# A change to a kernel

A Trainium2 kernel in Tile for eight cores. Each change is traced through the code before it is run; then its result is given, and at the end why.

## The reference

~~~python
import numpy as np
import jax
import jax.numpy as jnp
def _softmax(x, axis=-1):
    return jax.nn.softmax(x, axis=axis)
def _gelu(x):
    return jax.nn.gelu(x, approximate=True)
def _silu(x):
    return jax.nn.silu(x)
def _sigmoid(x):
    return jax.nn.sigmoid(x)
def _layernorm(x, axis=-1, eps=1e-05):
    m = jnp.mean(x, axis=axis, keepdims=True)
    v = jnp.var(x, axis=axis, keepdims=True)
    return (x - m) / jnp.sqrt(v + eps)
def _scatter_add(tgt, idx, src, axis=0):
    return tgt.at[idx].add(src)
def _segment_sum(src, seg, n):
    return jax.ops.segment_sum(src, seg, n)
kernel_name = 'mk_adj_preln_d1_adj_r2_d87f23'
def setup_float32(seed: int=0):
    np.random.seed(seed)
    _w = jnp.asarray
    def _rec_inputs():
        import jax
        import jax.numpy as jnp
        _gk = jax.random.key(0)
        x = -0.0002928 + 1 * jax.random.normal(jax.random.fold_in(_gk, 1), (4096, 512), jnp.float32)
        _a = jax.random.bernoulli(jax.random.fold_in(_gk, 2), 0.000976562, (4096, 4096))
        _a = jnp.logical_or(_a, jnp.swapaxes(_a, -1, -2))
        _a = jnp.logical_or(_a, jnp.eye(4096, dtype=bool))
        _af = _a.astype(jnp.float32)
        adj = _af
        return (x, adj)
    x, adj = _rec_inputs()
    def _L0_gnn_setup():
        import jax, jax.numpy as jnp
        import numpy as np
        import math
        SENT_DIM = 512
        N_SENT = 2048
        key = jax.random.key(0)
        ks = jax.random.split(key, 8)
        D = SENT_DIM
        s = 1.0 / math.sqrt(D)
        return {'sent_embed': jax.random.normal(ks[0], (N_SENT, D), dtype=jnp.float32), 'adj_tensor': jax.random.randint(ks[1], (N_SENT, N_SENT), 0, 2).astype(jnp.float32), 'W_q': jax.random.uniform(ks[2], (D, D), jnp.float32, -s, s), 'b_q': jax.random.uniform(ks[3], (D,), jnp.float32, -s, s), 'W_k': jax.random.uniform(ks[4], (D, D), jnp.float32, -s, s), 'b_k': jax.random.uniform(ks[5], (D,), jnp.float32, -s, s), 'W_v': jax.random.uniform(ks[6], (D, D), jnp.float32, -s, s), 'b_v': jax.random.uniform(ks[7], (D,), jnp.float32, -s, s)}
    _L0_gnn_all = _L0_gnn_setup()
    _L0_gnn_in = {k: v for k, v in _L0_gnn_all.items() if k in ('W_q', 'b_q', 'W_k', 'b_k', 'W_v', 'b_v')}
    del _L0_gnn_all
    return {'x': x, 'adj': adj, 'L0_gnn_W_q': _L0_gnn_in['W_q'], 'L0_gnn_b_q': _L0_gnn_in['b_q'], 'L0_gnn_W_k': _L0_gnn_in['W_k'], 'L0_gnn_b_k': _L0_gnn_in['b_k'], 'L0_gnn_W_v': _L0_gnn_in['W_v'], 'L0_gnn_b_v': _L0_gnn_in['b_v']}
def reference_float32(x, adj, L0_gnn_W_q, L0_gnn_b_q, L0_gnn_W_k, L0_gnn_b_k, L0_gnn_W_v, L0_gnn_b_v):
    import jax
    import jax.numpy as jnp
    def _L0_gnn_ref(sent_embed, adj_tensor, W_q, b_q, W_k, b_k, W_v, b_v):
        import jax, jax.numpy as jnp
        import numpy as np
        import math
        SENT_DIM = 512
        N_SENT = 2048
        q = sent_embed @ W_q.T + b_q
        k = sent_embed @ W_k.T + b_k
        v = sent_embed @ W_v.T + b_v
        scale = 1.0 / math.sqrt(sent_embed.shape[-1])
        z = scale * (q @ k.T)
        spare_z = z * adj_tensor
        spare_z = jnp.where(spare_z == 0.0, jnp.asarray(-10000.0, spare_z.dtype), spare_z)
        attn = jax.nn.softmax(spare_z, axis=1)
        out = attn @ v
        return jax.nn.relu(out)
    h = jnp.maximum(_layernorm(x, axis=-1), 0.0)
    x = x + _L0_gnn_ref(h, adj, L0_gnn_W_q, L0_gnn_b_q, L0_gnn_W_k, L0_gnn_b_k, L0_gnn_W_v, L0_gnn_b_v)
    return x
_drawn_inputs = setup_float32
def setup_float32(seed=0):
    import zlib
    import numpy as np
    out = dict(_drawn_inputs(seed))
    spreads = {}
    factors = {'L0_gnn_W_q': 5.579,
     'L0_gnn_b_q': 8.0,
     'L0_gnn_W_k': 5.623,
     'L0_gnn_b_k': 8.0,
     'L0_gnn_b_v': 3.31}
    for name, (base, spread) in spreads.items():
        noise = np.random.default_rng([zlib.crc32(name.encode()), seed]).standard_normal(out[name].shape)
        drawn = base * np.exp(spread * noise) if base else spread * noise
        out[name] = jnp.asarray(drawn.astype(out[name].dtype))
    for name, factor in factors.items():
        out[name] = (out[name] * factor).astype(out[name].dtype)
    return out
def setup_inputs():
    return {k: jnp.asarray(v).astype(jnp.bfloat16) for k, v in setup_float32(0).items()}
def reference(**inputs):
    out = reference_float32(**{k: v.astype(jnp.float32) for k, v in inputs.items()})
    return jax.tree.map(lambda v: v.astype(jnp.bfloat16), out)
~~~

## The kernel

This version passes the check below.

~~~python
import math
from concourse import mybir
import concourse.bass as bass
from concourse.masks import make_identity
A = mybir.AluOpType
F = mybir.ActivationFunctionType
BF = mybir.dt.bfloat16
F32 = mybir.dt.float32
G = [list(range(8))]
U = 1.0e4
def input_shard_spec():
    return {
        "x": (("core_a", "core_b", "hbm"), None),
        "adj": (("core_a", "core_b", "hbm"), None),
    }
def kernel(tc, ins, outs):
    nc = tc.nc
    P = 128
    D = 512
    x, adj = ins["x"], ins["adj"]
    Wq, Wk, Wv = ins["L0_gnn_W_q"], ins["L0_gnn_W_k"], ins["L0_gnn_W_v"]
    bq, bk, bv = ins["L0_gnn_b_q"], ins["L0_gnn_b_k"], ins["L0_gnn_b_v"]
    out = outs[0]
    psc = 1.0 / math.sqrt(D) / U
    with (
        tc.sbuf_pool(name="c", bufs=1) as cp,
        tc.sbuf_pool(name="w", bufs=2) as wp,
        tc.psum_pool(name="pz", bufs=2) as pz,
        tc.psum_pool(name="po", bufs=2) as po,
        tc.psum_pool(name="pm", bufs=2) as pm,
    ):
        xin = cp.tile([P, 4, D], BF, name="xin")
        for n in range(4):
            eng = nc.sync if n % 2 == 0 else nc.scalar
            eng.dma_start(out=xin[:, n, :], in_=x[n * P : (n + 1) * P, :])
        wk = cp.tile([P, 4, D], BF, name="wk")
        wq = cp.tile([P, 4, D], BF, name="wq")
        wv = cp.tile([P, 4, D], BF, name="wv")
        nc.scalar.dma_start(out=wq[:], in_=Wq.rearrange("(c p) d -> p c d", p=P))
        nc.sync.dma_start(out=wk[:], in_=Wk.rearrange("(c p) d -> p c d", p=P))
        bs = cp.tile([8, P], BF, name="bs")
        nc.scalar.dma_start(out=bs[0:4, :], in_=bq[:].rearrange("(c p) -> c p", p=P))
        nc.scalar.dma_start(out=bs[4:8, :], in_=bk[:].rearrange("(c p) -> c p", p=P))
        nc.sync.dma_start(out=wv[:], in_=Wv.rearrange("(c p) d -> p c d", p=P))
        bvb = cp.tile([P, D], BF, name="bvb")
        nc.scalar.dma_start(out=bvb[:], in_=bv[:].unsqueeze(0).to_broadcast([P, D]))
        adjs = []
        for q in range(4):
            a_ = cp.tile([P, 8, D], BF, name=f"adj{q}")
            nc.sync.dma_start(out=a_[:].rearrange("p r n -> p (r n)"), in_=adj[q * P : (q + 1) * P, :])
            adjs.append(a_)
        idn = cp.tile([P, P], BF, name="idn")
        make_identity(nc, idn[:])
        eps = cp.tile([P, 1], F32, name="eps")
        nc.vector.memset(eps[:], 1e-5)
        hT = cp.tile([P, 4, D], BF, name="hT")
        kT = [cp.tile([P, 8, 4, P], BF, name=f"kT{n}") for n in range(4)]
        for n in range(4):
            st = wp.tile([P, 6], F32, name="st")
            nc.vector.bn_stats(out=st[:], in_=xin[:, n, :])
            mv = wp.tile([P, 2], F32, name="mv")
            nc.vector.bn_aggr(out=mv[:], in_=st[:])
            sd = wp.tile([P, 1], F32, name="sd")
            nc.scalar.activation(out=sd[:], in_=mv[:, 1:2], func=F.Sqrt, bias=eps[:])
            rs = wp.tile([P, 1], F32, name="rs")
            nc.vector.reciprocal(out=rs[:], in_=sd[:])
            xn = wp.tile([P, D], BF, name="xn")
            nc.vector.tensor_scalar(out=xn[:], in0=xin[:, n, :], scalar1=mv[:, 0:1], scalar2=rs[:], op0=A.subtract, op1=A.mult)
            pt = pm.tile([P, 4, P], BF, name="pt", tag="pm")
            for c in range(4):
                nc.tensor.transpose(pt[:, c, :], xn[:, c * P : (c + 1) * P], idn[:])
            nc.scalar.activation(out=hT[:, :, n * P : (n + 1) * P], in_=pt[:], func=F.Relu)
        with tc.collective(replica_groups=G, shared_outs=[k[:] for k in kT], sems=4) as cc:
            for n in range(4):
                inc = cc.remote_dma_broadcast_einops(kT[n][:], hT[:, :, n * P : (n + 1) * P], remote_sem=cc.sems[n], repeat="R p c f -> S p R c f")
            for n in range(4):
                cc.wait_inc(cc.sems[n], inc, acquire=[kT[n][:]])
        bpt = pm.tile([P, 8], BF, name="bpt", tag="pm")
        nc.tensor.transpose(bpt[:], bs[:], idn[0:8, 0:8])
        bT = cp.tile([P, 8], BF, name="bT")
        nc.vector.tensor_copy(out=bT[:], in_=bpt[:])
        M = cp.tile([P, 4, D], BF, name="M")
        for dc in range(4):
            mp = pm.tile([P, D], F32, name="mp", tag="pm")
            for ec in range(4):
                nc.tensor.matmul(mp[:], wq[:, ec, dc * P : (dc + 1) * P], wk[:, ec, :], start=ec == 0, stop=ec == 3)
            nc.scalar.activation(out=M[:, dc, :], in_=mp[:], func=F.Copy)
        vp = pm.tile([P, 16], F32, name="vp", tag="pm")
        for dc in range(4):
            for ec in range(4):
                nc.tensor.matmul(vp[:, dc : dc + 1], wk[:, ec, dc * P : (dc + 1) * P], bT[:, ec : ec + 1], start=ec == 0, stop=ec == 3)
            for ec in range(4):
                nc.tensor.matmul(vp[:, 4 + dc : 5 + dc], wq[:, ec, dc * P : (dc + 1) * P], bT[:, 4 + ec : 5 + ec], start=ec == 0, stop=ec == 3)
        bqb = cp.tile([P, 4, P], BF, name="bqb")
        nc.vector.tensor_copy(out=bqb[:], in_=bT[:, 0:4].unsqueeze(2).to_broadcast([P, 4, P]))
        for ec in range(4):
            nc.tensor.matmul(vp[:, 8:9], bqb[:, ec, :], bT[:, 4 + ec : 5 + ec], start=ec == 0, stop=ec == 3)
        pb = cp.tile([P, 4], F32, name="pb")
        nc.vector.tensor_scalar(out=pb[:], in0=vp[:, 0:4], scalar1=psc, scalar2=None, op0=A.mult)
        gT = cp.tile([P, 4], BF, name="gT")
        nc.vector.tensor_copy(out=gT[:], in_=vp[:, 4:8])
        bb = cp.tile([P, 1], F32, name="bb")
        nc.vector.tensor_copy(out=bb[:], in_=vp[:, 8:9])
        pT = cp.tile([P, 4, D], BF, name="pT", tag="wq")
        for c in range(4):
            pp = pm.tile([P, D], F32, name="pp", tag="pm")
            for dc in range(4):
                nc.tensor.matmul(pp[:], M[:, dc, c * P : (c + 1) * P], hT[:, dc, :], start=dc == 0, stop=dc == 3)
            nc.scalar.activation(out=pT[:, c, :], in_=pp[:], func=F.Identity, bias=pb[:, c : c + 1], scale=psc)
        cps = pm.tile([P, 4], F32, name="cps", tag="pm")
        for q in range(4):
            for dc in range(4):
                nc.tensor.matmul(cps[:, q : q + 1], hT[:, dc, q * P : (q + 1) * P], gT[:, dc : dc + 1], start=dc == 0, stop=dc == 3)
        cq = cp.tile([P, 4], F32, name="cq")
        nc.vector.tensor_scalar(out=cq[:], in0=cps[:], scalar1=bb[:], scalar2=psc, op0=A.add, op1=A.mult)
        wvT = cp.tile([P, 4, D], BF, name="wvT", tag="wk")
        for dc in range(4):
            wpt = pm.tile([P, D], BF, name="wpt", tag="pm")
            for ec in range(4):
                nc.tensor.transpose(wpt[:, ec * P : (ec + 1) * P], wv[:, ec, dc * P : (dc + 1) * P], idn[:])
            nc.scalar.activation(out=wvT[:, dc, :], in_=wpt[:], func=F.Copy)
        vs = cp.tile([P, 4, D], BF, name="vs", tag="wv")
        vall = [cp.tile([P, 8, D], BF, name=f"va{i}") for i in range(4)]
        for u in range(2):
            for s in range(2):
                vps = pm.tile([P, D], F32, name="vps", tag="pm")
                for dc in range(4):
                    nc.tensor.matmul(vps[:], hT[:, dc, 256 * u + s : 256 * u + 256 : 2], wvT[:, dc, :], start=dc == 0, stop=dc == 3)
                nc.vector.tensor_tensor(out=vs[:, 2 * u + s, :], in0=vps[:], in1=bvb[:], op=A.add)
        with tc.collective(replica_groups=G, shared_outs=[k[:] for k in vall], sems=4) as cc:
            for n in range(4):
                inc = cc.remote_dma_broadcast_einops(vall[n][:], vs[:, n, :], remote_sem=cc.sems[n], repeat="R p f -> S p R f")
            for n in range(4):
                cc.wait_inc(cc.sems[n], inc, acquire=[vall[n][:]])
        def scores(q):
            t = wp.tile([P, 8, D], F32, name="t")
            mx = wp.tile([P, 4], F32, name="mx")
            for n in range(4):
                z = pz.tile([P, 2, 4, P], F32, name="z")
                for hf in range(2):
                    for c in range(4):
                        nc.tensor.matmul(z[:, hf, :, :], pT[:, c, q * P : (q + 1) * P], kT[n][:, 4 * hf : 4 * hf + 4, c, :], start=c == 0, stop=c == 3)
                tn = t[:, :, n * P : (n + 1) * P]
                nc.vector.scalar_tensor_tensor(out=tn, in0=z[:].rearrange("p h r n -> p (h r) n"), scalar=cq[:, q : q + 1], in1=adjs[q][:, :, n * P : (n + 1) * P], op0=A.add, op1=A.mult)
                ab = wp.tile([P, 8, P], BF, name="ab")
                nc.scalar.activation(out=ab[:], in_=tn, func=F.Abs)
                nc.scalar.activation(out=ab[:], in_=ab[:], func=F.Exp, scale=-1e30)
                nc.vector.tensor_tensor_reduce(out=tn, in0=tn, in1=ab[:], scale=1.0, scalar=-3e38, op0=A.subtract, op1=A.max, accum_out=mx[:, n : n + 1])
            nb = wp.tile([P, 1], F32, name="nb")
            nc.vector.tensor_reduce(out=nb[:], in_=mx[:], op=A.max, axis=mybir.AxisListType.X)
            nc.vector.tensor_scalar(out=nb[:], in0=nb[:], scalar1=-U, scalar2=None, op0=A.mult)
            pr = cp.tile([P, 4, 16, 64], BF, name="pr")
            tv = t[:].rearrange("p r n -> p (r n)").rearrange("p (k a j) -> p a k j", a=4, j=64)
            sm = wp.tile([P, 2], F32, name="sm")
            for hf in range(2):
                nc.scalar.activation(out=pr[:, 2 * hf : 2 * hf + 2, :, :], in_=tv[:, 2 * hf : 2 * hf + 2, :, :], func=F.Exp, bias=nb[:], scale=U, accum_out=sm[:, hf : hf + 1])
            rv = wp.tile([P, 1], F32, name="rv")
            nc.vector.tensor_tensor(out=rv[:], in0=sm[:, 0:1], in1=sm[:, 1:2], op=A.add)
            nc.vector.reciprocal(out=rv[:], in_=rv[:])
            X = cp.tile([P, 4, 16, 64], BF, name="X")
            for a in range(4):
                for b in range(4):
                    nc.sync.dma_start(out=X[32 * a : 32 * a + 32, b, :, :], in_=pr[32 * b : 32 * b + 32, a, :, :])
            PT = wp.tile([P, 16, 4, 32], F32, name="PT")
            for b in range(4):
                nc.vector.transpose(out=PT[:, :, b, :], in_=X[:, b, :, :].bitcast(F32))
            return PT, rv
        def values(q, PT, rv):
            o = po.tile([P, D], F32, name="o")
            w = PT[:].rearrange("p k b q -> p k (b q)").bitcast(BF)
            i = 0
            for us in range(4):
                u, s = us // 2, us % 2
                for r in range(8):
                    nc.tensor.matmul(o[:], w[:, 2 * r + u, s::2], vall[us][:, r, :], start=i == 0, stop=i == 31)
                    i += 1
            ob = cp.tile([P, D], F32, name="ob")
            nc.scalar.activation(out=ob[:], in_=o[:], func=F.Relu, scale=rv[:])
            og = wp.tile([P, D], BF, name="og")
            nc.vector.tensor_tensor(out=og[:], in0=ob[:], in1=xin[:, q, :], op=A.add)
            oa = cp.tile([P, 8, D], BF, name="oa")
            with tc.collective(replica_groups=G, shared_outs=[oa[:]], sems=1) as cc:
                inc = cc.remote_dma_broadcast_einops(oa[:], og[:], remote_sem=cc.sems[0], repeat="R p f -> S p R f")
                cc.wait_inc(cc.sems[0], inc, acquire=[oa[:]])
            nc.sync.dma_start(out=out.rearrange("(r n p) d -> n p r d", r=8, n=4)[q], in_=oa[:])
        res = {}
        res[0] = scores(0)
        res[1] = scores(1)
        for q in range(4):
            values(q, *res[q])
            if q + 2 < 4:
                res[q + 2] = scores(q + 2)
~~~

## The check

Each version is built for the chip and then run in the instruction-level simulator with its race detector on. The run must end, and the outputs must be finite and agree with the reference within bounds. A version can fail by a data race, a semaphore race, a deadlock, NaN or inf, wrong values, a read of memory that it has not written, or a refusal by the build. The simulator fills memory that was never written with NaN and refuses most reads of bytes that still belong to an earlier tile. Tile gives a tile its slot at its first write; tiles of one tag take their slots in the order in which the code first writes them, while other ready work may be reordered; a deadlock over slots is found when the kernel is built.

## Change 1, to the kernel above

~~~diff
--- before.py
+++ after.py
@@ -9,10 +9,8 @@
 G = [list(range(8))]
 U = 1.0e4
 def input_shard_spec():
-    return {
-        "x": (("core_a", "core_b", "hbm"), None),
-        "adj": (("core_a", "core_b", "hbm"), None),
-    }
+    ranks = ("core_a", "core_b", "hbm")
+    return {"x": (ranks, None), "adj": (ranks, None), "L0_gnn_W_k": (None, ranks)}
 def kernel(tc, ins, outs):
     nc = tc.nc
     P = 128
@@ -22,32 +20,39 @@
     bq, bk, bv = ins["L0_gnn_b_q"], ins["L0_gnn_b_k"], ins["L0_gnn_b_v"]
     out = outs[0]
     psc = 1.0 / math.sqrt(D) / U
+    def after(inst, first):
+        tc.add_manual_dep(
+            inst.ins,
+            first.ins.name,
+            mybir.DependencyInfo(mybir.DependencyClass.Sync, mybir.DependencyReason.DATA),
+            reason="DMA queue order",
+        )
     with (
         tc.sbuf_pool(name="c", bufs=1) as cp,
         tc.sbuf_pool(name="w", bufs=2) as wp,
-        tc.psum_pool(name="pz", bufs=2) as pz,
+        tc.psum_pool(name="pz", bufs=3) as pz,
         tc.psum_pool(name="po", bufs=2) as po,
-        tc.psum_pool(name="pm", bufs=2) as pm,
     ):
+        nc.scalar.preload_act_table(F.Sqrt)
         xin = cp.tile([P, 4, D], BF, name="xin")
         for n in range(4):
-            eng = nc.sync if n % 2 == 0 else nc.scalar
-            eng.dma_start(out=xin[:, n, :], in_=x[n * P : (n + 1) * P, :])
-        wk = cp.tile([P, 4, D], BF, name="wk")
+            nc.sync.dma_start(out=xin[:, n, :], in_=x[n * P : (n + 1) * P, :])
         wq = cp.tile([P, 4, D], BF, name="wq")
+        wk = cp.tile([P, 4, P], BF, name="wk")
+        bT = cp.tile([P, 8], BF, name="bT")
         wv = cp.tile([P, 4, D], BF, name="wv")
-        nc.scalar.dma_start(out=wq[:], in_=Wq.rearrange("(c p) d -> p c d", p=P))
-        nc.sync.dma_start(out=wk[:], in_=Wk.rearrange("(c p) d -> p c d", p=P))
-        bs = cp.tile([8, P], BF, name="bs")
-        nc.scalar.dma_start(out=bs[0:4, :], in_=bq[:].rearrange("(c p) -> c p", p=P))
-        nc.scalar.dma_start(out=bs[4:8, :], in_=bk[:].rearrange("(c p) -> c p", p=P))
+        nc.scalar.dma_start(out=wq[:], in_=Wq.rearrange("(p c) d -> p c d", c=4))
+        for i in range(2):
+            nc.scalar.dma_start(out=wk[:, :, 64 * i : 64 * i + 64], in_=Wk.rearrange("(p c) d -> p c d", c=4))
+        nc.scalar.dma_start(out=bT[:, 0:4], in_=bq[:].rearrange("(p c) -> p c", c=4))
+        nc.scalar.dma_start(out=bT[:, 4:8], in_=bk[:].rearrange("(p c) -> p c", c=4))
         nc.sync.dma_start(out=wv[:], in_=Wv.rearrange("(c p) d -> p c d", p=P))
         bvb = cp.tile([P, D], BF, name="bvb")
         nc.scalar.dma_start(out=bvb[:], in_=bv[:].unsqueeze(0).to_broadcast([P, D]))
-        adjs = []
-        for q in range(4):
+        adjs, adjd = [], []
+        for q in range(3):
             a_ = cp.tile([P, 8, D], BF, name=f"adj{q}")
-            nc.sync.dma_start(out=a_[:].rearrange("p r n -> p (r n)"), in_=adj[q * P : (q + 1) * P, :])
+            adjd.append(nc.sync.dma_start(out=a_[:].rearrange("p r n -> p (r n)"), in_=adj[q * P : (q + 1) * P, :]))
             adjs.append(a_)
         idn = cp.tile([P, P], BF, name="idn")
         make_identity(nc, idn[:])
@@ -55,6 +60,8 @@
         nc.vector.memset(eps[:], 1e-5)
         hT = cp.tile([P, 4, D], BF, name="hT")
         kT = [cp.tile([P, 8, 4, P], BF, name=f"kT{n}") for n in range(4)]
+        mg = cp.tile([P, 8, 258], BF, name="mg")
+        relus = []
         for n in range(4):
             st = wp.tile([P, 6], F32, name="st")
             nc.vector.bn_stats(out=st[:], in_=xin[:, n, :])
@@ -66,127 +73,172 @@
             nc.vector.reciprocal(out=rs[:], in_=sd[:])
             xn = wp.tile([P, D], BF, name="xn")
             nc.vector.tensor_scalar(out=xn[:], in0=xin[:, n, :], scalar1=mv[:, 0:1], scalar2=rs[:], op0=A.subtract, op1=A.mult)
-            pt = pm.tile([P, 4, P], BF, name="pt", tag="pm")
+            pt = pz.tile([P, 4, P], BF, name="pt", tag="z")
             for c in range(4):
                 nc.tensor.transpose(pt[:, c, :], xn[:, c * P : (c + 1) * P], idn[:])
-            nc.scalar.activation(out=hT[:, :, n * P : (n + 1) * P], in_=pt[:], func=F.Relu)
-        with tc.collective(replica_groups=G, shared_outs=[k[:] for k in kT], sems=4) as cc:
-            for n in range(4):
-                inc = cc.remote_dma_broadcast_einops(kT[n][:], hT[:, :, n * P : (n + 1) * P], remote_sem=cc.sems[n], repeat="R p c f -> S p R c f")
-            for n in range(4):
-                cc.wait_inc(cc.sems[n], inc, acquire=[kT[n][:]])
-        bpt = pm.tile([P, 8], BF, name="bpt", tag="pm")
-        nc.tensor.transpose(bpt[:], bs[:], idn[0:8, 0:8])
-        bT = cp.tile([P, 8], BF, name="bT")
-        nc.vector.tensor_copy(out=bT[:], in_=bpt[:])
-        M = cp.tile([P, 4, D], BF, name="M")
-        for dc in range(4):
-            mp = pm.tile([P, D], F32, name="mp", tag="pm")
-            for ec in range(4):
-                nc.tensor.matmul(mp[:], wq[:, ec, dc * P : (dc + 1) * P], wk[:, ec, :], start=ec == 0, stop=ec == 3)
-            nc.scalar.activation(out=M[:, dc, :], in_=mp[:], func=F.Copy)
-        vp = pm.tile([P, 16], F32, name="vp", tag="pm")
+            relus.append(nc.scalar.activation(out=hT[:, :, n * P : (n + 1) * P], in_=pt[:], func=F.Relu))
+        tc.keep_in_program_order(nc.scalar.preload_act_table(F.Exp))
+        ms = cp.tile([P, 258], BF, name="ms")
+        mp = po.tile([P, 4, 64], F32, name="mp", tag="o")
         for dc in range(4):
             for ec in range(4):
-                nc.tensor.matmul(vp[:, dc : dc + 1], wk[:, ec, dc * P : (dc + 1) * P], bT[:, ec : ec + 1], start=ec == 0, stop=ec == 3)
+                nc.tensor.matmul(mp[:, dc, :], wq[:, ec, dc * P : (dc + 1) * P], wk[:, ec, 0:64], start=ec == 0, stop=ec == 3)
+        vp = po.tile([P, 16], F32, name="vp", tag="o")
+        for ec in range(4):
+            nc.tensor.matmul(vp[:, 0:1], wk[:, ec, :], bT[:, ec : ec + 1], start=ec == 0, stop=ec == 3)
+        nc.scalar.activation(out=ms[:, 0:256], in_=mp[:].rearrange("p c d -> p (c d)"), func=F.Copy)
+        nc.scalar.activation(out=ms[:, 256:258].bitcast(F32), in_=vp[:, 0:1], func=F.Copy, scale=psc)
+        with tc.collective(replica_groups=G, shared_outs=[mg[:]] + [k[:] for k in kT], sems=5) as cc:
+            inc = cc.remote_dma_broadcast_einops(mg[:], ms[:], remote_sem=cc.sems[4], repeat="R p f -> S p R f")
+            for n in range(4):
+                inc = cc.remote_dma_broadcast_einops(kT[n][:], hT[:, :, n * P : (n + 1) * P], remote_sem=cc.sems[n], repeat="R p c f -> S p R c f")
+            cc.wait_inc(cc.sems[4], inc, acquire=[mg[:]])
+            for n in range(4):
+                cc.wait_inc(cc.sems[n], inc, acquire=[kT[n][:]])
+        after(adjd[0], relus[0])
+        after(adjd[1], relus[1])
+        after(adjd[2], relus[3])
+        wvT = cp.tile([P, 4, D], BF, name="wvT")
+        for dc in range(4):
+            wpt = pz.tile([P, D], BF, name="wpt", tag="z")
+            for ec in range(4):
+                nc.tensor.transpose(wpt[:, ec * P : (ec + 1) * P], wv[:, ec, dc * P : (dc + 1) * P], idn[:])
+            nc.vector.tensor_copy(out=wvT[:, dc, :], in_=wpt[:])
+        vs = cp.tile([P, 4, D], BF, name="vs", tag="wv")
+        vall = [cp.tile([P, 8, D], BF, name=f"va{i}") for i in range(4)]
+        for u in range(2):
+            for s in range(2):
+                vps = pz.tile([P, D], F32, name="vps", tag="z")
+                for dc in range(4):
+                    nc.tensor.matmul(vps[:], hT[:, dc, 256 * u + s : 256 * u + 256 : 2], wvT[:, dc, :], start=dc == 0, stop=dc == 3)
+                nc.vector.tensor_tensor(out=vs[:, 2 * u + s, :], in0=vps[:], in1=bvb[:], op=A.add)
+        for dc in range(4):
             for ec in range(4):
                 nc.tensor.matmul(vp[:, 4 + dc : 5 + dc], wq[:, ec, dc * P : (dc + 1) * P], bT[:, 4 + ec : 5 + ec], start=ec == 0, stop=ec == 3)
         bqb = cp.tile([P, 4, P], BF, name="bqb")
         nc.vector.tensor_copy(out=bqb[:], in_=bT[:, 0:4].unsqueeze(2).to_broadcast([P, 4, P]))
         for ec in range(4):
             nc.tensor.matmul(vp[:, 8:9], bqb[:, ec, :], bT[:, 4 + ec : 5 + ec], start=ec == 0, stop=ec == 3)
-        pb = cp.tile([P, 4], F32, name="pb")
-        nc.vector.tensor_scalar(out=pb[:], in0=vp[:, 0:4], scalar1=psc, scalar2=None, op0=A.mult)
         gT = cp.tile([P, 4], BF, name="gT")
         nc.vector.tensor_copy(out=gT[:], in_=vp[:, 4:8])
         bb = cp.tile([P, 1], F32, name="bb")
         nc.vector.tensor_copy(out=bb[:], in_=vp[:, 8:9])
-        pT = cp.tile([P, 4, D], BF, name="pT", tag="wq")
-        for c in range(4):
-            pp = pm.tile([P, D], F32, name="pp", tag="pm")
-            for dc in range(4):
-                nc.tensor.matmul(pp[:], M[:, dc, c * P : (c + 1) * P], hT[:, dc, :], start=dc == 0, stop=dc == 3)
-            nc.scalar.activation(out=pT[:, c, :], in_=pp[:], func=F.Identity, bias=pb[:, c : c + 1], scale=psc)
-        cps = pm.tile([P, 4], F32, name="cps", tag="pm")
+        cps = po.tile([P, 4], F32, name="cps", tag="o")
         for q in range(4):
             for dc in range(4):
                 nc.tensor.matmul(cps[:, q : q + 1], hT[:, dc, q * P : (q + 1) * P], gT[:, dc : dc + 1], start=dc == 0, stop=dc == 3)
         cq = cp.tile([P, 4], F32, name="cq")
         nc.vector.tensor_scalar(out=cq[:], in0=cps[:], scalar1=bb[:], scalar2=psc, op0=A.add, op1=A.mult)
-        wvT = cp.tile([P, 4, D], BF, name="wvT", tag="wk")
-        for dc in range(4):
-            wpt = pm.tile([P, D], BF, name="wpt", tag="pm")
-            for ec in range(4):
-                nc.tensor.transpose(wpt[:, ec * P : (ec + 1) * P], wv[:, ec, dc * P : (dc + 1) * P], idn[:])
-            nc.scalar.activation(out=wvT[:, dc, :], in_=wpt[:], func=F.Copy)
-        vs = cp.tile([P, 4, D], BF, name="vs", tag="wv")
-        vall = [cp.tile([P, 8, D], BF, name=f"va{i}") for i in range(4)]
-        for u in range(2):
-            for s in range(2):
-                vps = pm.tile([P, D], F32, name="vps", tag="pm")
-                for dc in range(4):
-                    nc.tensor.matmul(vps[:], hT[:, dc, 256 * u + s : 256 * u + 256 : 2], wvT[:, dc, :], start=dc == 0, stop=dc == 3)
-                nc.vector.tensor_tensor(out=vs[:, 2 * u + s, :], in0=vps[:], in1=bvb[:], op=A.add)
-        with tc.collective(replica_groups=G, shared_outs=[k[:] for k in vall], sems=4) as cc:
-            for n in range(4):
-                inc = cc.remote_dma_broadcast_einops(vall[n][:], vs[:, n, :], remote_sem=cc.sems[n], repeat="R p f -> S p R f")
-            for n in range(4):
-                cc.wait_inc(cc.sems[n], inc, acquire=[vall[n][:]])
-        def scores(q):
-            t = wp.tile([P, 8, D], F32, name="t")
-            mx = wp.tile([P, 4], F32, name="mx")
-            for n in range(4):
-                z = pz.tile([P, 2, 4, P], F32, name="z")
-                for hf in range(2):
-                    for c in range(4):
-                        nc.tensor.matmul(z[:, hf, :, :], pT[:, c, q * P : (q + 1) * P], kT[n][:, 4 * hf : 4 * hf + 4, c, :], start=c == 0, stop=c == 3)
-                tn = t[:, :, n * P : (n + 1) * P]
-                nc.vector.scalar_tensor_tensor(out=tn, in0=z[:].rearrange("p h r n -> p (h r) n"), scalar=cq[:, q : q + 1], in1=adjs[q][:, :, n * P : (n + 1) * P], op0=A.add, op1=A.mult)
-                ab = wp.tile([P, 8, P], BF, name="ab")
-                nc.scalar.activation(out=ab[:], in_=tn, func=F.Abs)
-                nc.scalar.activation(out=ab[:], in_=ab[:], func=F.Exp, scale=-1e30)
-                nc.vector.tensor_tensor_reduce(out=tn, in0=tn, in1=ab[:], scale=1.0, scalar=-3e38, op0=A.subtract, op1=A.max, accum_out=mx[:, n : n + 1])
+        pb = cp.tile([P, 4], F32, name="pb")
+        for i in range(2):
+            pi = slice(64 * i, 64 * i + 64)
+            nc.vector.tensor_copy(out=pb[pi, :], in_=mg[:].bitcast(F32)[pi, i::2, 128])
+        M = mg[:, :, 0:256].rearrange("p r (c d) -> p r c d", c=4)
+        M2 = cp.tile([P, 4, D], BF, name="M2", tag="wq")
+        nc.vector.tensor_copy(out=M2[:].rearrange("p c (r d) -> p r c d", d=64), in_=M)
+        pT = cp.tile([P, 4, D], BF, name="pT")
+        for c in range(4):
+            pp = po.tile([P, D], F32, name="pp", tag="o")
+            for dc in range(4):
+                nc.tensor.matmul(pp[:], M2[:, dc, c * P : (c + 1) * P], hT[:, dc, :], start=dc == 0, stop=dc == 3)
+            nc.scalar.activation(out=pT[:, c, :], in_=pp[:], func=F.Identity, bias=pb[:, c : c + 1], scale=psc)
+        ts, mxs, pend = {}, {}, []
+        def sub(q, n, ab):
+            tn = ts[q, n]
+            nc.vector.tensor_tensor_reduce(out=tn[:], in0=tn[:], in1=ab[:], scale=1.0, scalar=-3e38, op0=A.subtract, op1=A.max, accum_out=mxs[q][:, n : n + 1])
+        def scores(q, n):
+            if n == 0 and q == 3:
+                a_ = cp.tile([P, 8, D], BF, name="adj3", tag="adj0")
+                nc.sync.dma_start(out=a_[:].rearrange("p r n -> p (r n)"), in_=adj[q * P : (q + 1) * P, :])
+                adjs.append(a_)
+            if q not in mxs:
+                mxs[q] = wp.tile([P, 4], F32, name="mx")
+            t = wp.tile([P, 8, P], F32, name="t", bufs=8)
+            ts[q, n] = t
+            z = pz.tile([P, 2, 4, P], F32, name="z")
+            for hf in range(2):
+                for c in range(4):
+                    nc.tensor.matmul(z[:, hf, :, :], pT[:, c, q * P : (q + 1) * P], kT[n][:, 4 * hf : 4 * hf + 4, c, :], start=c == 0, stop=c == 3)
+            nc.vector.scalar_tensor_tensor(out=t[:], in0=z[:].rearrange("p h r n -> p (h r) n"), scalar=cq[:, q : q + 1], in1=adjs[q][:, :, n * P : (n + 1) * P], op0=A.add, op1=A.mult)
+            ab = wp.tile([P, 8, P], BF, name="ab", bufs=3)
+            nc.scalar.activation(out=ab[:], in_=t[:], func=F.Abs)
+            nc.scalar.activation(out=ab[:], in_=ab[:], func=F.Exp, scale=-1e30)
+            pend.append((q, n, ab))
+            if len(pend) > 1:
+                sub(*pend.pop(0))
+        prs = {}
+        def probs(q):
+            while pend and pend[0][0] == q:
+                sub(*pend.pop(0))
             nb = wp.tile([P, 1], F32, name="nb")
-            nc.vector.tensor_reduce(out=nb[:], in_=mx[:], op=A.max, axis=mybir.AxisListType.X)
+            nc.vector.tensor_reduce(out=nb[:], in_=mxs[q][:], op=A.max, axis=mybir.AxisListType.X)
             nc.vector.tensor_scalar(out=nb[:], in0=nb[:], scalar1=-U, scalar2=None, op0=A.mult)
-            pr = cp.tile([P, 4, 16, 64], BF, name="pr")
-            tv = t[:].rearrange("p r n -> p (r n)").rearrange("p (k a j) -> p a k j", a=4, j=64)
-            sm = wp.tile([P, 2], F32, name="sm")
-            for hf in range(2):
-                nc.scalar.activation(out=pr[:, 2 * hf : 2 * hf + 2, :, :], in_=tv[:, 2 * hf : 2 * hf + 2, :, :], func=F.Exp, bias=nb[:], scale=U, accum_out=sm[:, hf : hf + 1])
-            rv = wp.tile([P, 1], F32, name="rv")
-            nc.vector.tensor_tensor(out=rv[:], in0=sm[:, 0:1], in1=sm[:, 1:2], op=A.add)
+            pr = cp.tile([P, 4, 8, 2, 64], BF, name="pr")
+            sm = wp.tile([P, 4], F32, name="sm")
+            X = cp.tile([P, 4, 16, 64], BF, name="X")
+            for m in range(2):
+                for v in range(2):
+                    n = 2 * v + m
+                    nc.scalar.activation(
+                        out=pr[:, 2 * m : 2 * m + 2, :, v, :].rearrange("p a r j -> p r a j"),
+                        in_=ts[q, n][:].rearrange("p r (a j) -> p r a j", j=64),
+                        func=F.Exp, bias=nb[:], scale=U, accum_out=sm[:, n : n + 1],
+                    )
+                for a in range(2 * m, 2 * m + 2):
+                    for b in range(4):
+                        eng = nc.sync if b % 2 == 0 else nc.gpsimd
+                        eng.dma_start(out=X[32 * a : 32 * a + 32, b, :, :], in_=pr[32 * b : 32 * b + 32, a, :, :, :].rearrange("p r v j -> p (r v) j"))
+            rv = wp.tile([P, 1], F32, name="rv", bufs=4)
+            nc.vector.tensor_reduce(out=rv[:], in_=sm[:], op=A.add, axis=mybir.AxisListType.X)
             nc.vector.reciprocal(out=rv[:], in_=rv[:])
-            X = cp.tile([P, 4, 16, 64], BF, name="X")
-            for a in range(4):
-                for b in range(4):
-                    nc.sync.dma_start(out=X[32 * a : 32 * a + 32, b, :, :], in_=pr[32 * b : 32 * b + 32, a, :, :])
+            prs[q] = (X, rv)
+        def turn(q):
+            X, rv = prs[q]
             PT = wp.tile([P, 16, 4, 32], F32, name="PT")
             for b in range(4):
                 nc.vector.transpose(out=PT[:, :, b, :], in_=X[:, b, :, :].bitcast(F32))
-            return PT, rv
-        def values(q, PT, rv):
-            o = po.tile([P, D], F32, name="o")
+            prs[q] = (PT, rv)
+        def values(q, parts):
+            PT, rv = prs[q]
             w = PT[:].rearrange("p k b q -> p k (b q)").bitcast(BF)
-            i = 0
-            for us in range(4):
-                u, s = us // 2, us % 2
-                for r in range(8):
-                    nc.tensor.matmul(o[:], w[:, 2 * r + u, s::2], vall[us][:, r, :], start=i == 0, stop=i == 31)
-                    i += 1
-            ob = cp.tile([P, D], F32, name="ob")
-            nc.scalar.activation(out=ob[:], in_=o[:], func=F.Relu, scale=rv[:])
-            og = wp.tile([P, D], BF, name="og")
-            nc.vector.tensor_tensor(out=og[:], in0=ob[:], in1=xin[:, q, :], op=A.add)
-            oa = cp.tile([P, 8, D], BF, name="oa")
-            with tc.collective(replica_groups=G, shared_outs=[oa[:]], sems=1) as cc:
-                inc = cc.remote_dma_broadcast_einops(oa[:], og[:], remote_sem=cc.sems[0], repeat="R p f -> S p R f")
-                cc.wait_inc(cc.sems[0], inc, acquire=[oa[:]])
-            nc.sync.dma_start(out=out.rearrange("(r n p) d -> n p r d", r=8, n=4)[q], in_=oa[:])
-        res = {}
-        res[0] = scores(0)
-        res[1] = scores(1)
-        for q in range(4):
-            values(q, *res[q])
-            if q + 2 < 4:
-                res[q + 2] = scores(q + 2)
+            for lo, hi in parts:
+                o = po.tile([P, hi - lo], F32, name="o")
+                i = 0
+                for us in range(4):
+                    u, s = us // 2, us % 2
+                    for r in range(8):
+                        nc.tensor.matmul(o[:], w[:, 2 * r + u, s::2], vall[us][:, r, lo:hi], start=i == 0, stop=i == 31)
+                        i += 1
+                ob = wp.tile([P, hi - lo], BF, name="ob")
+                nc.scalar.activation(out=ob[:], in_=o[:], func=F.Relu, scale=rv[:])
+                og = wp.tile([P, hi - lo], BF, name="og")
+                nc.vector.tensor_tensor(out=og[:], in0=ob[:], in1=xin[:, q, lo:hi], op=A.add)
+                oa = cp.tile([P, 8, hi - lo], BF, name="oa")
+                with tc.collective(replica_groups=G, shared_outs=[oa[:]], sems=1) as cc:
+                    inc = cc.remote_dma_broadcast_einops(oa[:], og[:], remote_sem=cc.sems[0], repeat="R p f -> S p R f")
+                    cc.wait_inc(cc.sems[0], inc, acquire=[oa[:]])
+                nc.sync.dma_start(out=out.rearrange("(r n p) d -> n p r d", r=8, n=4)[q][:, :, lo:hi], in_=oa[:])
+        for q, n in ((0, 0), (1, 0), (0, 1), (1, 1), (0, 2), (0, 3), (1, 2), (1, 3)):
+            scores(q, n)
+        probs(0)
+        with tc.collective(replica_groups=G, shared_outs=[k[:] for k in vall], sems=4) as cc:
+            for n in range(4):
+                inc = cc.remote_dma_broadcast_einops(vall[n][:], vs[:, n, :], remote_sem=cc.sems[n], repeat="R p f -> S p R f")
+            for n in range(4):
+                cc.wait_inc(cc.sems[n], inc, acquire=[vall[n][:]])
+        full = [(0, 512)]
+        for n in range(4):
+            scores(2, n)
+        turn(0)
+        probs(1)
+        values(0, full)
+        for n in range(4):
+            scores(3, n)
+        turn(1)
+        probs(2)
+        values(1, full)
+        turn(2)
+        probs(3)
+        values(2, full)
+        turn(3)
+        values(3, [(0, 256), (256, 384), (384, 512)])
~~~

### Trace

1. Hunks in order.
 - Spec: `L0_gnn_W_k` sharded on columns, so Wk is [512, 64] per core.
 - Setup: `after` adds Sync edges. `pz` goes to 3 bufs and `pm` disappears.
 - Loads: `wq`, `wk`, `bT` use "(p c)"; `wk` is [P,4,128], filled twice; `bs` and `bpt` go. Three adj tiles are preloaded.
 - Front: `ms`/`mg` carry a slice of M plus an fp32 bias. One collective has 5 semaphores. `M2` takes tag "wq"; `pT` and `wvT` get their own slots.
 - Main: `t` is per (q, n) with 8 bufs, `ab` 3, `rv` 4. `sub` is delayed through `pend`; `adj3` takes tag "adj0". `pr` is [P,4,8,2,64]; X DMAs alternate sync and gpsimd. `turn` is split off, the V collective moves later, and `values` takes column parts.

2. PSUM. `z` is 2·4·128·4 = 4096 bytes, two banks; three bufs make six. Tag "o" is at most 2048 bytes, so two bufs make two. The total is 8 of 8. `pt`, `wpt` and `vps` use tag "z"; `mp`, `vp`, `cps` and `pp` use "o". No reader of `pm` remains.

3. Slots of "o". Is there a cycle? `mp` takes one and `vp` the other. `cps` needs `mp` released by the `ms[:, 0:256]` activation, which needs only matmuls. `pp` 0 needs `vp` released by `bb`, traced before it and not dependent on `pp`. `pp` 1 needs `cps` read by `cq`. The chain runs forward.

4. Accumulation in shared banks. `mp[:, dc, :]` runs four complete groups in succession. `vp[:, 0:1]` closes with ec=3 before `vp[:, 4:5]` starts. The Trainium skill's PSUM page says that a first matmul clears bits over the bank but not data, so finished columns survive. The scalar read of `vp[:, 0:1]` and later PE writes are in one tile, so Tile orders them.

5. Contraction layout. wq, wk and both halves of bT all place e = 4p+c at (p, c). For every ec the operands agree, so the sum over (p, ec) covers e from 0 to 511 once. `wv` keeps "(c p)", and its transposes index `wv[:, ec, ...]` into columns ec·128, which agrees.

6. Bias route. The two wk copies make output partition p hold local column p mod 64. The gather puts rank r at `mg[:, r, :]`. For i=0, `i::2` gives r=0,2,4,6 on partitions 0..63; column c is d' = 128c+p, rank 2c. For i=1, ranks 1,3,5,7 on partitions 64..127 give d' = 64(2c+1)+p-64 = 128c+p. Both are right. Row 258 bf16 is 516 bytes and offset 512 is a multiple of 4; bitcast gives index 128 of 129. The scale `psc` is applied once here and once to `pp`, as the affine needs.

7. M2. `mg[:, r, 64c+d]` goes to `M2[:, c, 64r+d]`; for r=7, c=3 columns 448..511. Complete. Slot "wq" is last read by the `vp[:, 4 + dc]` matmuls, traced earlier, so the write waits for them.

8. Raw fp32 travels as bf16 in `ms[:, 256:258]`. Could a low half look like NaN? It may have a NaN bit pattern, but only the remote DMA carries it as bf16 and the sole compute reader bitcasts back. A same-dtype copy moves bytes, so pb stays finite. Whether the simulator checks bytes in a copy is not printed.

9. Collective. The wait on `cc.sems[4]` uses `inc` from the last kT broadcast, not from the mg one. Are these equal? Every broadcast covers the same eight ranks from 128 partitions, but how inc is formed is not printed, so no fault can be derived. Each semaphore gets one broadcast, and mg and all kT are acquired.

10. Manual edges. adjd[0] with relus[0], adjd[1] with relus[1], adjd[2] with relus[3]. Could an edge to a later instruction close a loop? The Relu chain needs xin, eps and idn, none from adj; adj loads need nothing from Relu otherwise. Either direction is acyclic.

11. `t`, 8 slots. The first eight calls are (0,0),(1,0),(0,1),(1,1),(0,2),(0,3),(1,2),(1,3). `scores(2, 0..3)` then needs four. probs(0) frees the four q=0 tiles and slots come from a free pool, so nothing needs probs(1). scores(3, ·) follows probs(1), which frees four more.

12. `pend`. After the eighth call it holds (1,3). probs(0) sees q=1 at the head and all q=0 subs are traced. scores(2,0) emits sub(1,3), before probs(1). scores(3,0) emits sub(2,3), before probs(2). probs(3) drains (3,3). Thus all four mx columns exist before each reduce. `ab` has at most two live of 3. mx(2) is first written after probs(0), and mx(3) after probs(1).

13. Single-buffer tiles. X(1) in probs(1) follows turn(0); X(2) follows turn(1); X(3) follows turn(2). pr(q+1) needs only X(q) DMAs landed. PT(2) follows values(0), PT(3) values(1). adj3 is loaded at scores(3,0), after all readers of adj0.

14. Index of pr. Chunk n=2v+m, inner (a' j), belongs to k=2r+v, a=2m+a'. For n=3: v=1, m=1, a=2,3, offsets 384..511, right. The DMA merges (r v) with steps 128 and 64 into 16 steps of 64, matching X. All four `sm` columns are written. DMAs for m=0 read a=0,1, written by n=0 and 2, both issued earlier in code.

15. SBUF in bytes. c pool: xin, wq, wv, hT, wvT, pT 6·4096=24576; wk, bvb, bqb 3072; adj 24576; kT 32768; vall 32768; mg 4128; ms 544; pr, X, oa 24576; idn 256; bT, eps, gT, bb, cq, pb 192. Sum 147456. w pool: t 32768, ab 6144, PT 16384, xn, ob, og 6144, small 576: 62016. Total 209472 against about 212,800, below the old layout's about 210112.

16. Values. Parts (0,256),(256,384),(384,512) cover 512 columns; `o`, `og` and `oa` use hi-lo consistently. `ob` in bf16 adds one rounding. vall's collective is traced before values(0); vs keeps its slot until then. Plain gpsimd DMAs touch only SBUF, which is legal.

17. Weighing: no step leads to a failure. The riskiest new access is the fp32 bias packed in mg, closed by `mg[:].bitcast(F32)[pi, i::2, 128]` matching rank 2c+i. What remains open is the shared `inc` and unseen builder helpers. The forecast is a pass.

Verdict before the run: it passes the check (chance of passing: 77 in 100).

### Result

The version produced NaN or inf.

~~~text
concourse.bass_interp.WorkerFailure: Worker process crashed during simulation: 6 (exit code 1), 8 (exit code 1)
Worker 6 raised bass_rust.NonfiniteError: ms_208 has 2 nan elements, 0.006056201550387597%
(The other workers' errors are in this exception's `raised`, and on stderr.)
~~~

## Trying a fix

The message counts 2 NaN elements in `ms`; 2 of 128·258 = 33024 bf16 elements is 0.006056 %. Step 8 raised the bit pattern but dismissed it. `ms[:, 256:258].bitcast(F32)` stores an fp32 bias, and the broadcast of `ms[:]` reads its arbitrary low half as bf16, where an all-ones exponent with a nonzero mantissa is NaN. That the check fires at this read is likely. The two filled halves of `wk` repeat each bias on partitions p and p+64, so one bad value gives two elements. The change's bf16 `ms` with the packed bias set it off. A repair must give the broadcast a dtype in which every word is finite. Declaring `ms` and `mg` F32 does so: a packed word's exponent is that of its finite upper bf16. Splitting the bias would round it.

~~~diff
--- before.py
+++ after.py
@@ -61,5 +61,5 @@
         hT = cp.tile([P, 4, D], BF, name="hT")
         kT = [cp.tile([P, 8, 4, P], BF, name=f"kT{n}") for n in range(4)]
-        mg = cp.tile([P, 8, 258], BF, name="mg")
+        mg = cp.tile([P, 8, 129], F32, name="mg")
         relus = []
         for n in range(4):
@@ -79,5 +79,5 @@
             relus.append(nc.scalar.activation(out=hT[:, :, n * P : (n + 1) * P], in_=pt[:], func=F.Relu))
         tc.keep_in_program_order(nc.scalar.preload_act_table(F.Exp))
-        ms = cp.tile([P, 258], BF, name="ms")
+        ms = cp.tile([P, 129], F32, name="ms")
         mp = po.tile([P, 4, 64], F32, name="mp", tag="o")
         for dc in range(4):
@@ -87,6 +87,6 @@
         for ec in range(4):
             nc.tensor.matmul(vp[:, 0:1], wk[:, ec, :], bT[:, ec : ec + 1], start=ec == 0, stop=ec == 3)
-        nc.scalar.activation(out=ms[:, 0:256], in_=mp[:].rearrange("p c d -> p (c d)"), func=F.Copy)
-        nc.scalar.activation(out=ms[:, 256:258].bitcast(F32), in_=vp[:, 0:1], func=F.Copy, scale=psc)
+        nc.scalar.activation(out=ms[:].bitcast(BF)[:, 0:256], in_=mp[:].rearrange("p c d -> p (c d)"), func=F.Copy)
+        nc.scalar.activation(out=ms[:, 128:129], in_=vp[:, 0:1], func=F.Copy, scale=psc)
         with tc.collective(replica_groups=G, shared_outs=[mg[:]] + [k[:] for k in kT], sems=5) as cc:
             inc = cc.remote_dma_broadcast_einops(mg[:], ms[:], remote_sem=cc.sems[4], repeat="R p f -> S p R f")
@@ -133,6 +133,6 @@
         for i in range(2):
             pi = slice(64 * i, 64 * i + 64)
-            nc.vector.tensor_copy(out=pb[pi, :], in_=mg[:].bitcast(F32)[pi, i::2, 128])
-        M = mg[:, :, 0:256].rearrange("p r (c d) -> p r c d", c=4)
+            nc.vector.tensor_copy(out=pb[pi, :], in_=mg[pi, i::2, 128])
+        M = mg[:].bitcast(BF)[:, :, 0:256].rearrange("p r (c d) -> p r c d", c=4)
         M2 = cp.tile([P, 4, D], BF, name="M2", tag="wq")
         nc.vector.tensor_copy(out=M2[:].rearrange("p c (r d) -> p r c d", d=64), in_=M)
~~~

Both tiles keep 516 bytes per row, so space and the broadcast's bytes are unchanged. Words 0 to 127 hold pairs of finite bf16 values and word 128 holds the finite bias, so neither an fp32 read nor a bf16 read of the first 256 elements meets NaN. The new risk is bitcasting whole F32 tiles to bf16 before slicing, close to the printed `PT` use. A fault later in the run, hidden so far, weighs more. A pass remains likely. Chance of passing: 86 in 100.

The patched version passed the check.

The pass confirms that the F32 declaration ends the NaN report; the patched version was not run on a chip. The patch only quiets the check: `ms` and `mg` carry the same 516 bytes a row as before. It adds no order and gives up no part of the change. The try's "A repair must give the broadcast a dtype" is too strong, since bf16 parts of the bias, each finite, would serve too. Its "Splitting the bias would round it" holds for two parts; three bf16 parts have room for the 24 significant bits of an fp32 value.

## Why change 1 failed

The message's percentage shows the deciding rule at work: `ms` was tested for finiteness as 33024 bf16 elements, the dtype in which it was declared and in which the broadcast reads it. The message does not tell those two apart. Before the change the bias stayed in F32 tiles, `vp` and `pb`.

On a chip the DMA moves bytes, since the Trainium skill's DMA page makes the cast a case of differing dtypes and both ends here are BF, and the reader bitcasts back to fp32, so only the checker objects.

The trace in hindsight. Step 8 reached the place and granted that a half "may have a NaN bit pattern", then closed on "A same-dtype copy moves bytes". That argument serves the chip and leaves the check open; the statement that byte checking is not printed was no closing line. The check lists NaN or inf as a failure, and the code gives the odds: 64 distinct low halves on each of eight cores, about one in 256 a NaN. A count of about two bad values over the run would have made the failure an expectation.

Step 17's "no step leads to a failure" was false, since step 8 did lead to one. Step 17 named the packed bias as the riskiest access, but closed it by `mg[:].bitcast(F32)[pi, i::2, 128]`, which settles rank and column and says nothing of the bf16 view of `ms`. The patched version keeps that rank and column mapping, so step 6 holds for it too.

To carry over. When fp32 data is packed by `bitcast` into a bf16 tile that is then sent or read as bf16, estimate how often a low half has a NaN or inf pattern, and test the checker's finiteness rule apart from what the chip's byte copy does.
